# Re-staging of the attention front and output tail across the sixteen head slots on the tensor, scalar and vector engines

A Trainium2 kernel in raw Bass, reviewed for correctness before it was run.

## The reference

~~~python
import numpy as np
import jax
import jax.numpy as jnp
def _softmax(x, axis=-1):
    return jax.nn.softmax(x, axis=axis)
def _gelu(x):
    return jax.nn.gelu(x, approximate=True)
def _silu(x):
    return jax.nn.silu(x)
def _sigmoid(x):
    return jax.nn.sigmoid(x)
def _layernorm(x, axis=-1, eps=1e-5):
    m = jnp.mean(x, axis=axis, keepdims=True)
    v = jnp.var(x, axis=axis, keepdims=True)
    return (x - m) / jnp.sqrt(v + eps)
def _scatter_add(tgt, idx, src, axis=0):
    return tgt.at[idx].add(src)
def _segment_sum(src, seg, n):
    return jax.ops.segment_sum(src, seg, n)
kernel_name = 'mk_adj_resnorm_d1_adj_512_ba9077'
def setup_inputs(seed: int = 0):
    np.random.seed(seed)
    _w = jnp.asarray
    def _rec_inputs():
        import jax
        import jax.numpy as jnp
        _gk = jax.random.key(seed)
        x = 7.22e-05 + 1 * jax.random.normal(jax.random.fold_in(_gk, 1), (128, 64, 512), jnp.float32)
        _a = jax.random.bernoulli(jax.random.fold_in(_gk, 2), 0.125, (64, 64))
        _a = jnp.logical_or(_a, jnp.swapaxes(_a, -1, -2))
        _a = jnp.logical_or(_a, jnp.eye(64, dtype=bool))
        adj = _a.astype(jnp.int32)
        return x, adj
    x, adj = _rec_inputs()
    def _L0_gnn_setup():
        import jax, jax.numpy as jnp
        import numpy as np
        LEAKY_ALPHA = 0.01
        NEG_INF = -1000000000.0
        LN_EPS = 1e-05
        def _gat_heads(x, adj, W, a):
            O = W.shape[-1]
            Wh = jnp.einsum('bnf,hfo->bhno', x, W)
            f1 = jnp.einsum('bhno,ho->bhn', Wh, a[:, :O])
            f2 = jnp.einsum('bhno,ho->bhn', Wh, a[:, O:])
            e = f1[:, :, :, None] + f2[:, :, None, :]
            e = jnp.where(e > 0, e, LEAKY_ALPHA * e)
            e = jnp.where(adj[None, None] > 0, e, NEG_INF)
            attn = jax.nn.softmax(e, axis=-1)
            return jnp.einsum('bhnm,bhmo->bhno', attn, Wh)
        key = jax.random.key(seed)
        ks = jax.random.split(key, 10)
        B, N, F_in, F_hid, H, F_out, D_ff = (8, 2048, 512, 512, 4, 512, 512)
        s = 0.05
        return {'enc_inputs': jax.random.normal(ks[0], (B, N, F_in), jnp.float32), 'adj': jax.random.randint(ks[1], (N, N), 0, 2, jnp.int32), 'W_heads': jax.random.normal(ks[2], (H, F_in, F_hid), jnp.float32) * s, 'a_heads': jax.random.normal(ks[3], (H, 2 * F_hid), jnp.float32) * s, 'W_out': jax.random.normal(ks[4], (H * F_hid, F_out), jnp.float32) * s, 'a_out': jax.random.normal(ks[5], (2 * F_out,), jnp.float32) * s, 'w1': jax.random.normal(ks[6], (F_out, D_ff), jnp.float32) * s, 'b1': jnp.zeros((D_ff,), jnp.float32), 'w2': jax.random.normal(ks[7], (D_ff, F_out), jnp.float32) * s, 'b2': jnp.zeros((F_out,), jnp.float32), 'ln_gamma': jnp.ones((F_out,), jnp.float32), 'ln_beta': jnp.zeros((F_out,), jnp.float32)}
    _L0_gnn_all = _L0_gnn_setup()
    _L0_gnn_in = {k: v for k, v in _L0_gnn_all.items() if k in ('W_heads', 'a_heads', 'W_out', 'a_out', 'w1', 'b1', 'w2', 'b2', 'ln_gamma', 'ln_beta', )}
    del _L0_gnn_all
    return {
        "x": x,
        "adj": adj,
        "L0_gnn_W_heads": _L0_gnn_in["W_heads"],
        "L0_gnn_a_heads": _L0_gnn_in["a_heads"],
        "L0_gnn_W_out": _L0_gnn_in["W_out"],
        "L0_gnn_a_out": _L0_gnn_in["a_out"],
        "L0_gnn_w1": _L0_gnn_in["w1"],
        "L0_gnn_b1": _L0_gnn_in["b1"],
        "L0_gnn_w2": _L0_gnn_in["w2"],
        "L0_gnn_b2": _L0_gnn_in["b2"],
        "L0_gnn_ln_gamma": _L0_gnn_in["ln_gamma"],
        "L0_gnn_ln_beta": _L0_gnn_in["ln_beta"],
    }
def reference(x, adj, L0_gnn_W_heads, L0_gnn_a_heads, L0_gnn_W_out, L0_gnn_a_out, L0_gnn_w1, L0_gnn_b1, L0_gnn_w2, L0_gnn_b2, L0_gnn_ln_gamma, L0_gnn_ln_beta):
    import jax
    import jax.numpy as jnp
    def _L0_gnn_ref(enc_inputs, adj, W_heads, a_heads, W_out, a_out, w1, b1, w2, b2, ln_gamma, ln_beta):
        import jax, jax.numpy as jnp
        import numpy as np
        LEAKY_ALPHA = 0.01
        NEG_INF = -1000000000.0
        LN_EPS = 1e-05
        def _gat_heads(x, adj, W, a):
            O = W.shape[-1]
            Wh = jnp.einsum('bnf,hfo->bhno', x, W)
            f1 = jnp.einsum('bhno,ho->bhn', Wh, a[:, :O])
            f2 = jnp.einsum('bhno,ho->bhn', Wh, a[:, O:])
            e = f1[:, :, :, None] + f2[:, :, None, :]
            e = jnp.where(e > 0, e, LEAKY_ALPHA * e)
            e = jnp.where(adj[None, None] > 0, e, NEG_INF)
            attn = jax.nn.softmax(e, axis=-1)
            return jnp.einsum('bhnm,bhmo->bhno', attn, Wh)
        B, N, _ = enc_inputs.shape
        h = jax.nn.elu(_gat_heads(enc_inputs, adj, W_heads, a_heads))
        h = jnp.transpose(h, (0, 2, 1, 3)).reshape(B, N, -1)
        out = _gat_heads(h, adj, W_out[None], a_out[None])[:, 0]
        out = jax.nn.elu(out)
        ffn = jnp.maximum(out @ w1 + b1, 0.0) @ w2 + b2
        y = ffn + out
        mu = jnp.mean(y, axis=-1, keepdims=True)
        var = jnp.var(y, axis=-1, keepdims=True)
        return (y - mu) / jnp.sqrt(var + LN_EPS) * ln_gamma + ln_beta
    x = _layernorm(x + _L0_gnn_ref(x, adj, L0_gnn_W_heads, L0_gnn_a_heads, L0_gnn_W_out, L0_gnn_a_out, L0_gnn_w1, L0_gnn_b1, L0_gnn_w2, L0_gnn_b2, L0_gnn_ln_gamma, L0_gnn_ln_beta), axis=-1)
    return x
_drawn_inputs = setup_inputs
def setup_inputs(seed=0):
    import zlib
    import numpy as np
    out = dict(_drawn_inputs(seed))
    spreads = {'L0_gnn_b1': (0.0, 0.1),
     'L0_gnn_b2': (0.0, 0.1),
     'L0_gnn_ln_gamma': (1.0, 0.2),
     'L0_gnn_ln_beta': (0.0, 0.1)}
    factors = {}
    for name, (base, spread) in spreads.items():
        noise = np.random.default_rng([zlib.crc32(name.encode()), seed]).standard_normal(out[name].shape)
        drawn = base * np.exp(spread * noise) if base else spread * noise
        out[name] = jnp.asarray(drawn.astype(out[name].dtype))
    for name, factor in factors.items():
        out[name] = (out[name] * factor).astype(out[name].dtype)
    return out
~~~

## The kernel before

This version passed the check below.

Parts that the change does not touch are left out, as marked.

~~~python
from contextlib import ExitStack
import numpy as np
def build(nc, x, x_t, adj, w_heads, a_heads, w_out, a_out, w1, b1, w2, b2, gamma, beta, mid, out):
    import concourse.bass as bass
    from concourse import mybir
    F32, F32R = mybir.dt.float32, mybir.dt.float32r
    ALU, ACT = mybir.AluOpType, mybir.ActivationFunctionType
    AX = mybir.AxisListType.X
    P = 128
    N = adj.shape[0]
    NH, F, O = w_heads.shape
    FT = F // P
    OT = O // P
    CB = 4
    CP = CB // 2
    T = CB * N
    CHUNKS = x.shape[0] // T
    TILES = NH * OT
    GQ = FT * CP
    LAG = 3
    RING = LAG + 1
    ALPHA = 0.01
    MASKED, OPEN = -1.0e9, 3.0e38
    DT = w1.shape[1] // P
    EPS = 1e-5
# ... lines 26 to 29 left out
    with ExitStack() as ctx:
        def sb(name, shape, dt=F32):
            return ctx.enter_context(nc.sbuf_tensor(name, shape, dt))
        def sem(name):
            return ctx.enter_context(nc.semaphore(name))
        with nc.sbuf_tensor("wh_raw", [P, NH, FT, O], F32) as wh_raw, \
                nc.sbuf_tensor("wo_raw", [P, TILES, O], F32) as wo_raw:
            pass
        with ExitStack() as feed_forward:
            def sb_ff(name, shape, dt=F32):
                return feed_forward.enter_context(nc.sbuf_tensor(name, shape, dt))
            with nc.sbuf_tensor("w1_raw", [P, FT, DT * P], F32) as w1_raw, \
                    nc.sbuf_tensor("w2_raw", [P, DT, F], F32) as w2_raw:
# ... lines 43 to 67 left out
        with nc.sbuf_tensor("diag", [P, 2, CP, NH, N], F32R) as diag:
# ... lines 69 to 83 left out
        o_buf = sb("o_buf", [P, O])
        row_max = sb("row_max", [P, CP * NH])
        row_sum = sb("row_sum", [P, CP * NH])
        row_inv = sb("row_inv", [P, CP * NH])
# ... lines 88 to 99 left out
        with nc.sbuf_tensor("adj_i", [P, N], mybir.dt.int32) as adj_i:
            pass
        limit = sb("limit", [P, N])
        def bank(name):
            return ctx.enter_context(nc.psum_tensor(name, [P, 512], F32))
# ... lines 105 to 120 left out
        diag_done, spread_ps, scores_done, exps_done = (
            sem("diag_done"), sem("spread_ps"), sem("scores_done"), sem("exps_done"))
        attn_done, attn_t_ps, attn_t_hi_done, attn_t_lo_done = (
            sem("attn_done"), sem("attn_t_ps"), sem("attn_t_hi_done"), sem("attn_t_lo_done"))
        front_step = sem("front_step")
        g_ps, g_hi_done, g_lo_done = sem("g_ps"), sem("g_hi_done"), sem("g_lo_done")
        h_ps_done, h_exp, h_min, h_elu, h_hi_done, h_lo_done, t_done = (
# ... lines 128 to 150 left out
        block = ctx.enter_context(nc.Block())
        f2_hi, f2_lo = (s[:, :].rearrange("p (a h) -> p a h", a=CP) for s in (row_max, row_sum))
        attn_flat = attn[:, :, :, :, :].rearrange("p a h d n -> p (a h d n)")
        attn_g = attn[:, :, :, :, :].rearrange("p a h d n -> p (a h) d n")
        scores_g, attn_copy = attn_g[:, :, 0, :], attn_g[:, :, 1, :]
        HALF = TILES // 2
        a_all = wo_raw[:, HALF:HALF + 2 * NH, :]
        HEAD_TILES = NH * FT
# ... lines 159 to 161 left out
        LAST = CHUNKS - 1
        LAYERS_TILES, LAYERS_PAIRS = CHUNKS * TILES, CHUNKS * CP
        first_of = lambda c: isinstance(c, int) and c == 0
        def chunks(eng, iteration):
            iteration(0, 0, first=True, last=False)
            iteration(1, 1, first=False, last=False)
            with eng.Fori(1, CHUNKS // 2 - 1, 1) as i:
                iteration(i * 2, 0, first=False, last=False)
                iteration(i * 2 + 1, 1, first=False, last=False)
            iteration(CHUNKS - 2, 0, first=False, last=False)
            iteration(CHUNKS - 1, 1, first=False, last=True)
        @block.sync
        def _(sp):
# ... lines 175 to 262 left out
        def _(pe):
# ... lines 264 to 279 left out
            def transpose_attn(c, p):
                if p == 0:
                    pe.wait_ge(attn_done, c + 1)
                else:
                    pe.wait_ge(attn_t_lo_done, c * CP + p)
                for h in range(NH):
# ... lines 286 to 288 left out
            def gather(c, q):
# ... lines 290 to 299 left out
                for b in range(2):
                    to = g_banks[q % 4][:, b * T:(b + 1) * T]
                    xb = x_split[:, 2 * p + b, ft * P:(ft + 1) * P]
                    mm(to, xb, attn_t_hi[:, p, :, b * N:(b + 1) * N], start=True, stop=False)
                    last = mm(to, xb, attn_t_lo[:, p, :, b * N:(b + 1) * N], start=False, stop=True)
                last.then_inc(g_ps, 1)
            def head(c, v):
# ... lines 307 to 311 left out
                for ft in range(FT):
                    if v == 0:
                        pe.wait_ge(g_lo_done, c * GQ + max((ft + 1) * CP, 5))
                    w_hi = wh_hi[:, h, ft, ot * P:(ot + 1) * P]
                    w_lo = wh_lo[:, h, ft, ot * P:(ot + 1) * P]
# ... lines 317 to 333 left out
            def spread2(c, in_loop):
                pe.wait_ge(diag2_done, c + 1)
                if in_loop:
                    pe.wait_ge(g_lo_done, (c + 2) * GQ)
                else:
                    after(pe, o_elu, c * CP)
                mm(x_ps[1][:, 0:P], same_batch[:, :].bitcast(F32), attn2[:, :, :], start=True, stop=True)\
                    .then_inc(spread2_ps, 1)
            def transpose_attn2(c):
                pe.wait_ge(attn2_done, c + 1)
                for p in range(CP):
                    last = transpose(x_ps[1][:, p * P:(p + 1) * P], attn2_bd[:, p, :], ident[:, :])
                last.then_inc(attn2_t_ps, 1)
            def attend2(c, p):
                pe.wait_ge(t_lo_done, c * CP + p + 1)
                if p == 0:
                    pe.wait_ge(attn2_t_lo_done, c + 1)
                else:
                    pe.wait_ge(o_elu, c * CP + p)
                to = x_ps[1][:, :]
                mm(to, attn2_t_hi[:, p, :], t_hi[:, :], start=True, stop=False)
                mm(to, attn2_t_hi[:, p, :], t_lo[:, :], start=False, stop=False)
                mm(to, attn2_t_lo[:, p, :], t_hi[:, :], start=False, stop=True).then_inc(o_ps, 1)
            def iteration(c, par, first, last):
                second = isinstance(c, int) and c == 1
                for q in range(GQ):
                    if q in (0, 4) and not first:
                        add_out(c - 1, 1 - par, TILES - LAG + q // 4, second)
                    gather(c, q)
                if not first:
                    add_out(c - 1, 1 - par, TILES - 1, second)
                for v in range(TILES):
                    if first and v % OT == 0:
                        pe.wait_ge(wh_lo_done, FT * (v // OT + 1))
                    head(c, v)
                    if v >= LAG:
                        add_out(c, par, v - LAG, first)
                    if not first:
                        if v == 3:
                            spread2(c - 1, True)
                        if v == 9:
                            transpose_attn2(c - 1)
                        if v == 11:
                            attend2(c - 1, 0)
                        if v == 14:
                            attend2(c - 1, 1)
                    if not last:
                        if v == 1:
                            logits_of(c + 1)
                        if v == 6:
                            spread(c + 1)
                        if v == 11:
                            transpose_attn(c + 1, 0)
                        if v == 13:
                            transpose_attn(c + 1, 1)
            def transpose_o(c, par, turn, p):
                if p == 0:
                    pe.wait_ge(o_load[par], turn * 16)
                after(pe, ot_lo_done, c * CP + p)
                for ft in range(FT):
                    last = transpose(ot_ps[:, ft * P:(ft + 1) * P], o_in[:, par, p, ft * P:(ft + 1) * P],
                                     ident[:, :])
                last.then_inc(ot_ps_done, 1)
            def hidden(c, dt):
                if dt == 0:
                    pe.wait_ge(ot_lo_done, (c + 1) * CP)
                after(pe, hid_done, c * DT + dt - 1)
                to = hid_ps[dt % 2][:, 0:T]
                for ft in range(FT):
                    a, b = (w[:, ft, dt * P:(dt + 1) * P] for w in (w1_hi, w1_lo))
                    mm(to, a, ot_hi[:, ft, :], start=ft == 0, stop=False)
                    mm(to, a, ot_lo[:, ft, :], start=False, stop=False)
                    end = mm(to, b, ot_hi[:, ft, :], start=False, stop=ft == FT - 1)
                end.then_inc(hid_ps_done, 1)
            def result(c, p):
                after(pe, y_done, (c - 1) * CP + p + 1)
                if first_of(c):
                    pe.wait_ge(t_lo_done, LAST * CP)
                for dt in range(DT):
                    if p == 0:
                        pe.wait_ge(hid_lo_done, c * DT + dt + 1)
                    a, b = (s[:, dt, p * P:(p + 1) * P] for s in (hid_hi, hid_lo))
                    to = y_ps[p][:, :]
                    mm(to, a, w2_hi[:, dt, :], start=dt == 0, stop=False)
                    mm(to, a, w2_lo[:, dt, :], start=False, stop=False)
                    end = mm(to, b, w2_hi[:, dt, :], start=False, stop=dt == DT - 1)
                end.then_inc(y_ps_done, 1)
            def ff_iteration(c, par, last, next_turn):
# ... lines 422 to 454 left out
            ff_iteration(CHUNKS - 2, 0, False, CHUNKS // 2)
            ff_iteration(LAST, 1, True, None)
        @block.scalar
        def _(act):
# ... lines 459 to 472 left out
            def exps(c):
                act.wait_ge(scores_done, c + 1)
                act.activation(scores_g, scores_g, exp).then_inc(exps_done, 1)
            def attn_t_round(c, p):
                act.wait_ge(attn_t_ps, c * CP + p + 1)
                after(act, g_ps, c * GQ)
                act.activation(attn_t_hi[:, p, :, :].rearrange("p h n -> p (h n)"), x_ps[0][:, :], copy)\
                    .then_inc(attn_t_hi_done, 1)
            def exps2(c):
                act.wait_ge(scores2_done, c + 1)
                act.activation(attn2[:, :, :], attn2[:, :, :], exp).then_inc(exps2_done, 1)
            def attn2_t_round(c):
                act.wait_ge(attn2_t_ps, c + 1)
                after(act, o_ps, c * CP)
                act.activation(attn2_t_hi[:, :, :].rearrange("p a n -> p (a n)"), x_ps[1][:, 0:CP * P], copy)\
                    .then_inc(attn2_t_hi_done, 1)
            def t_round(c, par, p):
                if p == 0:
                    act.wait_ge(t_done, (c + 1) * TILES)
                after(act, o_ps, c * CP + p)
                act.activation(t_hi[:, :], t_ps[par][p][:, :], copy).then_inc(t_hi_done, 1)
            def out_exp(c, p):
                act.wait_ge(o_ps, c * CP + p + 1)
                act.wait_ge(logits2_done, c + 1)
                after(act, mid_out, (c * CP + p) * 16)
                act.activation(o_buf[:, :], x_ps[1][:, :], exp).then_inc(o_exp, 1)
            def iteration(c, par, first, last):
                for q in range(GQ):
                    g_round(c, q)
                for v in range(TILES):
                    act.wait_ge(h_ps_done, c * TILES + v + 1)
                    after(act, h_lo_done, c * TILES + v - 1)
                    act.activation(h_full[:, v % 2, :], h_ps[v % 2][:, 0:T], exp).then_inc(h_exp, 1)
                    if first:
                        wo_round(v)
                    else:
                        if v == 6:
                            exps2(c - 1)
                        if v == 10:
                            attn2_t_round(c - 1)
                            t_round(c - 1, 1 - par, 0)
                        if v == 12:
                            out_exp(c - 1, 0)
                            t_round(c - 1, 1 - par, 1)
                        if v == 15:
                            out_exp(c - 1, 1)
                    if not last:
                        if v in (1, 4, 7, 10):
                            x_round(c + 1, v // 3)
                        if v == 8:
                            exps(c + 1)
                        if v == 12:
                            attn_t_round(c + 1, 0)
                        if v == 14:
                            attn_t_round(c + 1, 1)
                    elif v >= TILES - FT:
                        weights_round(v - (TILES - FT))
                    act.wait_ge(h_elu, c * TILES + v + 1)
                    after(act, t_done, c * TILES + v - LAG)
                    act.activation(h_hi[:, v % RING, :], h_full[:, v % 2, :], copy).then_inc(h_hi_done, 1)
            def weights_round(ft):
                act.wait_ge(w_in, 32)
                act.activation(w1_hi[:, ft, :], w1_raw[:, ft, :], copy).then_inc(w_hi_done, 1)
                act.activation(w2_hi[:, ft, :], w2_raw[:, ft, :], copy).then_inc(w_hi_done, 1)
            def ot_round(c, p):
                act.wait_ge(ot_ps_done, c * CP + p + 1)
                after(act, hid_ps_done, c * DT)
                act.activation(ot_hi[:, :, p * P:(p + 1) * P],
                               ot_ps[:, :].rearrange("p (f n) -> p f n", f=FT), copy).then_inc(ot_hi_done, 1)
            def deviation(c, k, ready, done):
                act.wait_ge(ready, (c + 1) * CP)
                act.activation(std[:, k, :], moments[:, k, :, 1], ACT.Sqrt, bias=eps[:, :]).then_inc(done, 1)
            def ff_iteration(c, par, first, last):
                second = isinstance(c, int) and c == 1
                if second:
                    out_exp(LAST, 0)
                    t_round(LAST, LAST % 2, 1)
                for dt in range(DT):
                    if dt == 2:
                        if second:
                            out_exp(LAST, 1)
                        if not first:
                            deviation(c - 1, 0, mean_done, std_done)
                    act.wait_ge(hid_ps_done, c * DT + dt + 1)
                    after(act, hid_lo_done, c * DT + dt - 1)
                    act.activation(hid[:, dt % 2, :], hid_ps[dt % 2][:, 0:T], ACT.Relu, bias=b1_col[:, dt:dt + 1])\
                        .then_inc(hid_done, 1)
                    act.wait_ge(hid_done, c * DT + dt + 1)
# ... lines 561 to 567 left out
                if first:
                    attn2_t_round(LAST)
                    t_round(LAST, LAST % 2, 0)
                else:
                    deviation(c - 1, 1, mean2_done, std2_done)
                if not last:
                    ot_round(c + 1, 1)
            def wo_round(k):
                act.wait_ge(wo_in[k // HALF], 16)
                act.activation(wo_hi[:, k, :], wo_raw[:, k, :], copy).then_inc(wo_hi_done, 1)
            for h in range(NH):
                act.wait_ge(wh_in[h], 16)
                for ft in range(FT):
                    act.activation(wh_hi[:, h, ft, :], wh_raw[:, h, ft, :], copy).then_inc(wh_hi_done, 1)
                x_round(0, h)
            exps(0)
            attn_t_round(0, 0)
            attn_t_round(0, 1)
            chunks(act, iteration)
            for p in range(CP):
                ot_round(0, p)
            act.wait_ge(row_in, 64)
            act.wait_ge(eps_done, 1)
            chunks(act, ff_iteration)
            deviation(LAST, 0, mean_done, std_done)
            deviation(LAST, 1, mean2_done, std2_done)
        @block.vector
        def _(dve):
            tt, ts, stt = nc.vector.tensor_tensor, nc.vector.tensor_scalar, nc.vector.scalar_tensor_tensor
            def logits_out(c):
                dve.wait_ge(logits_ps, c + 1)
                after(dve, diag_done, c * 2)
                nc.vector.tensor_copy(logits[:, :, :].rearrange("p a k -> p (a k)"),
                                      x_ps[0][:, 0:CP * 2 * NH]).then_inc(f2_step, 1)
                f2 = logits[:, :, NH:2 * NH]
                dve.wait_ge(f2_step, c * 2 + 1)
                nc.vector.tensor_copy(f2_hi.bitcast(F32R), f2).then_inc(f2_step, 1)
                dve.wait_ge(f2_step, c * 2 + 2)
                tt(f2_lo, f2, f2_hi, ALU.subtract).then_inc(logits_sb, 1)
            def scores(c):
                dve.wait_ge(spread_ps, c + 1)
                dve.wait_ge(logits_sb, c + 1)
                spread_view = x_ps[0][:, :].rearrange("p (a h n) -> p a h n", a=CP, h=NH)
                f1 = logits[:, :, 0:NH].unsqueeze(3).to_broadcast([P, CP, NH, N])
                sc, base = scores_g, c * 6
                tt(attn[:, :, :, 0, :], spread_view, f1, ALU.add).then_inc(front_step, 1)
                dve.wait_ge(front_step, base + 1)
                stt(sc, sc, ALPHA, sc, ALU.mult, ALU.max).then_inc(front_step, 1)
                dve.wait_ge(front_step, base + 2)
                tt(sc, sc, limit[:, :].unsqueeze(1).to_broadcast([P, CP * NH, N]), ALU.min)\
                    .then_inc(front_step, 1)
                dve.wait_ge(front_step, base + 3)
                nc.vector.tensor_reduce(row_max[:, :], sc, AX, ALU.max).then_inc(front_step, 1)
                dve.wait_ge(front_step, base + 4)
                tt(sc, sc, row_max[:, :].unsqueeze(2).to_broadcast([P, CP * NH, N]), ALU.subtract)\
                    .then_inc(scores_done, 1)
            def normalise(c):
                base = c * 6 + 4
                dve.wait_ge(exps_done, c + 1)
                nc.vector.tensor_reduce(row_sum[:, :], scores_g, AX, ALU.add).then_inc(front_step, 1)
                dve.wait_ge(front_step, base + 1)
                nc.vector.reciprocal(row_inv[:, :], row_sum[:, :]).then_inc(front_step, 1)
                dve.wait_ge(front_step, base + 2)
                inv = row_inv[:, :].unsqueeze(2).to_broadcast([P, CP * NH, N])
                tt(attn_copy, scores_g, inv, ALU.mult)
                tt(scores_g, scores_g, inv, ALU.mult).then_inc(attn_done, 1)
            def attn_t_rest(c, p):
                dve.wait_ge(attn_t_hi_done, c * CP + p + 1)
                hi, lo = (s[:, p, :, :].rearrange("p h n -> p (h n)") for s in (attn_t_hi, attn_t_lo))
                tt(lo, x_ps[0][:, :], hi.bitcast(F32), ALU.subtract).then_inc(attn_t_lo_done, 1)
            def g_rest(c, q):
                ft, p = q // CP, q % CP
                dve.wait_ge(g_hi_done, c * GQ + q + 1)
                hi, lo = (s[:, :, ft, p * P:(p + 1) * P].rearrange("p h (b n) -> p b h n", b=2)
                          for s in (g_hi, g_lo))
                tt(lo, g_banks[q % 4][:, :].rearrange("p (b h n) -> p b h n", b=2, h=NH), hi.bitcast(F32),
                   ALU.subtract).then_inc(g_lo_done, 1)
            def logits2_of(c, par, p):
                if p == 0:
                    dve.wait_ge(t_done, (c + 1) * TILES)
                    dve.wait_ge(a_row_in, 16)
                    after(dve, mid_out, c * CP * 16)
                    after(dve, diag2_done, c)
                base = c * (2 * CP - 1 + 6)
                for k in (2 * p, 2 * p + 1):
                    j = k % 2
                    done, by = (logits2_done, 1) if k == 2 * CP - 1 else (tail_step, 1)
                    if k:
                        dve.wait_ge(tail_step, base + k)
                    nc.vector.tensor_tensor_reduce(
                        out=o_buf[:, :], in0=t_ps[par][p][:, :], in1=a_row[:, j, :], scale=1.0, scalar=0.0,
                        op0=ALU.mult, op1=ALU.add, accum_out=logits2[:, j, p:p + 1]).then_inc(done, by)
            def scores2(c):
                base = c * (2 * CP - 1 + 6) + 2 * CP - 1
                sc, flat = attn2[:, :, :], attn2[:, :, :].rearrange("p a n -> p (a n)")
                dve.wait_ge(spread2_ps, c + 1)
                dve.wait_ge(logits2_done, c + 1)
                tt(sc, x_ps[1][:, 0:P].rearrange("p (a n) -> p a n", a=CP),
                   logits2[:, 0, :].unsqueeze(2).to_broadcast([P, CP, N]), ALU.add).then_inc(tail_step, 1)
                dve.wait_ge(tail_step, base + 1)
                stt(flat, flat, ALPHA, flat, ALU.mult, ALU.max).then_inc(tail_step, 1)
                dve.wait_ge(tail_step, base + 2)
                tt(sc, sc, limit[:, :].unsqueeze(1).to_broadcast([P, CP, N]), ALU.min).then_inc(tail_step, 1)
                dve.wait_ge(tail_step, base + 3)
                nc.vector.tensor_reduce(row_max2[:, :], sc, AX, ALU.max).then_inc(tail_step, 1)
                dve.wait_ge(tail_step, base + 4)
                tt(sc, sc, row_max2[:, :].unsqueeze(2).to_broadcast([P, CP, N]), ALU.subtract)\
                    .then_inc(scores2_done, 1)
            def normalise2(c):
                base = c * (2 * CP - 1 + 6) + 2 * CP - 1 + 4
                dve.wait_ge(exps2_done, c + 1)
                nc.vector.tensor_reduce(row_sum2[:, :], attn2[:, :, :], AX, ALU.add).then_inc(tail_step, 1)
                dve.wait_ge(tail_step, base + 1)
                nc.vector.reciprocal(row_inv2[:, :], row_sum2[:, :]).then_inc(tail_step, 1)
                dve.wait_ge(tail_step, base + 2)
                for half in range(2):
                    rows = slice(half * N, (half + 1) * N)
                    last = tt(attn2_bd[rows, :, half * N:(half + 1) * N], attn2[rows, :, :],
                              row_inv2[rows, :].unsqueeze(2).to_broadcast([N, CP, N]), ALU.mult)
                last.then_inc(attn2_done, 1)
            def attn2_t_rest(c):
                dve.wait_ge(attn2_t_hi_done, c + 1)
                hi, lo = (s[:, :, :].rearrange("p a n -> p (a n)") for s in (attn2_t_hi, attn2_t_lo))
                tt(lo, x_ps[1][:, 0:CP * P], hi.bitcast(F32), ALU.subtract).then_inc(attn2_t_lo_done, 1)
            def t_rest(c, par, p):
                dve.wait_ge(t_hi_done, c * CP + p + 1)
                tt(t_lo[:, :], t_ps[par][p][:, :], t_hi[:, :].bitcast(F32), ALU.subtract)\
                    .then_inc(t_lo_done, 1)
            def out_elu(c, p):
                dve.wait_ge(o_exp, c * CP + p + 1)
                ts(o_buf[:, :], o_buf[:, :], 1.0, -1.0, ALU.min, ALU.add).then_inc(o_min, 1)
                dve.wait_ge(o_min, c * CP + p + 1)
                tt(o_buf[:, :], x_ps[1][:, :], o_buf[:, :], ALU.max).then_inc(o_elu, 1)
            def iteration(c, par, first, last):
                for q in range(GQ):
                    g_rest(c, q)
                for v in range(TILES):
                    dve.wait_ge(h_exp, c * TILES + v + 1)
                    full = h_full[:, v % 2, :]
                    ts(full, full, 1.0, -1.0, ALU.min, ALU.add).then_inc(h_min, 1)
                    dve.wait_ge(h_min, c * TILES + v + 1)
                    tt(full, h_ps[v % 2][:, 0:T], full, ALU.max).then_inc(h_elu, 1)
                    if first:
                        dve.wait_ge(wo_hi_done, v + 1)
                        tt(wo_lo[:, v, :], wo_raw[:, v, :], wo_hi[:, v, :].bitcast(F32), ALU.subtract)\
                            .then_inc(wo_lo_done, 1)
                    else:
                        if v < CP:
                            logits2_of(c - 1, 1 - par, v)
                        if v == 5:
                            scores2(c - 1)
                        if v == 7:
                            normalise2(c - 1)
                        if v == 10:
                            attn2_t_rest(c - 1)
                            t_rest(c - 1, 1 - par, 0)
                        if v == 12:
                            out_elu(c - 1, 0)
                            t_rest(c - 1, 1 - par, 1)
                        if v == 15:
                            out_elu(c - 1, 1)
                    if not last:
                        if v == 2:
                            logits_out(c + 1)
                        if v == 7:
                            scores(c + 1)
                        if v == 9:
                            normalise(c + 1)
                        if v == 12:
                            attn_t_rest(c + 1, 0)
                        if v == 14:
                            attn_t_rest(c + 1, 1)
                    elif v >= TILES - FT:
                        weights_rest(v - (TILES - FT))
            def weights_rest(ft):
                for k, (raw, hi, lo) in enumerate(((w1_raw, w1_hi, w1_lo), (w2_raw, w2_hi, w2_lo))):
                    dve.wait_ge(w_hi_done, 2 * ft + k + 1)
                    tt(lo[:, ft, :], raw[:, ft, :], hi[:, ft, :].bitcast(F32), ALU.subtract).then_inc(w_lo_done, 1)
            def ot_rest(c, p):
                dve.wait_ge(ot_hi_done, c * CP + p + 1)
                hi, lo = (s[:, :, p * P:(p + 1) * P] for s in (ot_hi, ot_lo))
                tt(lo, ot_ps[:, :].rearrange("p (f n) -> p f n", f=FT), hi.bitcast(F32), ALU.subtract)\
                    .then_inc(ot_lo_done, 1)
            def moments_of(c, k, source, step, ready):
                for p in range(CP):
                    dve.wait_ge(step, c * CP + p + 1)
                    nc.vector.bn_stats(stats[:, k, p, :], source[:, p, :]).then_inc(stats_done[k], 1)
                dve.wait_ge(stats_done[k], (c + 1) * CP)
                dve.sem_inc(aggr_turn, 1)
                for p in range(CP):
                    nc.vector.bn_aggr(moments[:, k, p, :], stats[:, k, p, :]).then_inc(ready, 1)
            def inverse(c, k, done):
                dve.wait_ge(done, c + 1)
                nc.vector.reciprocal(inv_std[:, k, :], std[:, k, :]).then_inc(inv_done[k], 1)
                dve.wait_ge(inv_done[k], c + 1)
            def norms(c, rest1, rest2):
                for p in range(CP):
                    dve.wait_ge(y_ps_done, c * CP + p + 1)
                    dve.wait_ge(ob_done, c * CP + p + 1)
                    tt(y[:, p, :], y_ps[p][:, :], ob[:, p, :], ALU.add).then_inc(y_done, 1)
                    if p == 0 and rest1:
                        ot_rest(c + 1, 1)
                if first_of(c):
                    out_elu(LAST, 0)
                    t_rest(LAST, LAST % 2, 1)
                moments_of(c, 0, y, y_done, mean_done)
                for p in range(CP):
                    dve.wait_ge(mean_done, c * CP + p + 1)
                    stt(z[:, p, :], y[:, p, :], moments[:, 0, p, 0:1], gamma_row[:, :], ALU.subtract,
                        ALU.mult).then_inc(scaled, 1)
                if first_of(c):
                    out_elu(LAST, 1)
                inverse(c, 0, std_done)
                for p in range(CP):
                    dve.wait_ge(xb_done, c * CP + p + 1)
                    dve.wait_ge(scaled, c * CP + p + 1)
                    stt(z[:, p, :], z[:, p, :], inv_std[:, 0, p:p + 1], xb[:, p, :], ALU.mult, ALU.add)\
                        .then_inc(z_done, 1)
                moments_of(c, 1, z, z_done, mean2_done)
# ... lines 787 to 789 left out
                for p in range(CP):
                    after(dve, store[p], c * 16)
                    dve.wait_ge(mean2_done, c * CP + p + 1)
                    ts(res[:, p, :], z[:, p, :], moments[:, 1, p, 0:1], inv_std[:, 1, p:p + 1],
                       ALU.subtract, ALU.mult).then_inc(res_done, 1)
            def ff_iteration(c, par, first, last):
                if first:
# ... lines 797 to 799 left out
                    attn2_t_rest(LAST)
                    t_rest(LAST, LAST % 2, 0)
                else:
                    norms(c - 1, True, not last)
            dve.wait_ge(adj_in, 32)
            ts(limit[:, :], adj_i[:, :], 0.0, OPEN, ALU.is_gt, ALU.mult).then_inc(limit_done, 1)
            dve.wait_ge(limit_done, 1)
            ts(limit[:, :], limit[:, :], MASKED, None, ALU.add).then_inc(limit_done, 1)
            dve.wait_ge(limit_done, 2)
            dve.wait_ge(const_done, 1)
            nc.vector.memset(attn2_bd[:, :, :], 0.0)
            for i in range(HEAD_TILES):
                h, ft = i // FT, i % FT
                dve.wait_ge(wh_in[h], 16)
                dve.wait_ge(a_heads_in[h], 16)
                for j in range(2):
                    after(dve, u_done, 2 * i + j - 1)
                    nc.vector.tensor_tensor_reduce(
                        out=h_ps[j][:, :], in0=wh_raw[:, h, ft, :], in1=a_all[:, 2 * h + j, :], scale=1.0, scalar=0.0,
                        op0=ALU.mult, op1=ALU.add, accum_out=u[:, ft, j * NH + h:j * NH + h + 1])\
                        .then_inc(u_done, 1)
            logits_out(0)
            scores(0)
            normalise(0)
            attn_t_rest(0, 0)
            attn_t_rest(0, 1)
            nc.vector.memset(eps[:, :], EPS).then_inc(eps_done, 1)
            chunks(dve, iteration)
            for p in range(CP):
# ... lines 829 to 835 left out
        def _(pool):
            tt = nc.gpsimd.tensor_tensor
            def x_rest(c, b):
                n = c * CB + b
                pool.wait_ge(x_hi_done, n + 1)
                rest = x_split[N:P, b, :]
                tt(rest, x_dup[N:P, :], rest.bitcast(F32), ALU.subtract).then_inc(x_lo_done, 1)
                pool.wait_ge(x_lo_done, n + 1)
            def diagonal(c):
                pool.wait_ge(logits_sb, c + 1)
                pool.wait_ge(logits_ps, c + 1)
                for k, part in enumerate((f2_hi, f2_lo)):
                    tt(diag[:, k, :, :, :], part.unsqueeze(3).to_broadcast([P, CP, NH, N]),
                       node_ident[:, :].unsqueeze(1).unsqueeze(1).to_broadcast([P, CP, NH, N]), ALU.mult)\
                        .then_inc(diag_done, 1)
            def diagonal2(c):
                pool.wait_ge(logits2_done, c + 1)
                after(pool, attn2_done, c)
                tt(attn2[:, :, :], logits2[:, 1, :].unsqueeze(2).to_broadcast([P, CP, N]),
                   node_ident[:, :].unsqueeze(1).to_broadcast([P, CP, N]), ALU.mult).then_inc(diag2_done, 1)
            def iteration(c, par, first, last):
                for v in range(TILES):
                    pool.wait_ge(h_hi_done, c * TILES + v + 1)
                    tt(h_lo[:, v % RING, :], h_full[:, v % 2, :], h_hi[:, v % RING, :].bitcast(F32),
                       ALU.subtract).then_inc(h_lo_done, 1)
                    if v == 1 and not first:
                        diagonal2(c - 1)
# ... lines 863 to 877 left out
            def ff_iteration(c, par, turn):
                for dt in range(DT):
                    pool.wait_ge(hid_hi_done, c * DT + dt + 1)
                    after(pool, y_ps_done, c * CP)
                    tt(hid_lo[:, dt, :], hid[:, dt % 2, :], hid_hi[:, dt, :].bitcast(F32), ALU.subtract)\
                        .then_inc(hid_lo_done, 1)
                    if first_of(c) and dt == 0:
# ... lines 885 to 893 left out
            pool.wait_ge(const_step, 4)
            tt(same_batch[:, :], in_batch, in_batch, ALU.mult).then_inc(const_step, 1)
            nc.gpsimd.affine_select(out=ident[:, :], in_=ident[:, :], compare_op=ALU.not_equal, fill=1.0,
                                    base=0, pattern=[[-1, P]], channel_multiplier=1)\
                .then_inc(const_step, 1)
            pool.wait_ge(const_step, 6)
            tt(node_ident[:, :], ident[:, 0:N], ident[:, N:P], ALU.add).then_inc(const_done, 1)
            pool.wait_ge(const_done, 1)
            for i in range(HEAD_TILES):
                h, ft = i // FT, i % FT
                pool.wait_ge(wh_hi_done, i + 1)
                pool.wait_ge(u_done, 2 * (i + 1))
                tt(wh_lo[:, h, ft, :], wh_raw[:, h, ft, :], wh_hi[:, h, ft, :].bitcast(F32), ALU.subtract)\
                    .then_inc(wh_lo_done, 1)
                if i == HEAD_TILES - FT - 1:
# ... lines 909 to 923 left out
_INS = ["x", "x_t", "adj", "w_heads", "a_heads", "w_out", "a_out", "w1", "b1", "w2", "b2", "gamma", "beta"]
def kernel(**inputs):
# ... lines 926 to 940 left out
    args = [nc.dram_tensor(f"in_{k}", arrays[f"in_{k}"].shape, mybir.dt.from_np(arrays[f"in_{k}"].dtype),
                           kind="ExternalInput").ap() for k in _INS]
    mid = nc.dram_tensor("mid", x.shape, mybir.dt.float32, kind="Internal").ap()
    out = nc.dram_tensor("out", x.shape, mybir.dt.float32, kind="ExternalOutput").ap()
# ... lines 945 to 948 left out
~~~

## The change

The change spreads the per-chunk side work more evenly over the `TILES` slots, so that no slot puts a long burst on one engine. The vector engine's `scores` and `normalise` are cut into single steps (`raw_scores`, `leaky`, `masked`, `highest`, `below_highest`, `sums_of`, `scaled_by`) placed in slots 5 to 10. The previous chunk's second attention moves about one slot earlier, and its first `t_round`/`t_rest` moves to slots 1 and 3. The next chunk's attention transposes move one slot later; arithmetic and semaphore totals are meant to stay the same.

~~~diff
--- before.py
+++ after.py
@@ -370,22 +370,22 @@
                         add_out(c, par, v - LAG, first)
                     if not first:
                         if v == 3:
                             spread2(c - 1, True)
-                        if v == 9:
+                        if v == 8:
                             transpose_attn2(c - 1)
-                        if v == 11:
+                        if v == 10:
                             attend2(c - 1, 0)
-                        if v == 14:
+                        if v == 13:
                             attend2(c - 1, 1)
                     if not last:
                         if v == 1:
                             logits_of(c + 1)
-                        if v == 6:
+                        if v == 5:
                             spread(c + 1)
-                        if v == 11:
+                        if v == 12:
                             transpose_attn(c + 1, 0)
-                        if v == 13:
+                        if v == 14:
                             transpose_attn(c + 1, 1)
             def transpose_o(c, par, turn, p):
                 if p == 0:
                     pe.wait_ge(o_load[par], turn * 16)
@@ -505,26 +505,27 @@
                     act.activation(h_full[:, v % 2, :], h_ps[v % 2][:, 0:T], exp).then_inc(h_exp, 1)
                     if first:
                         wo_round(v)
                     else:
-                        if v == 6:
+                        if v == 1:
+                            t_round(c - 1, 1 - par, 0)
+                        if v == 5:
                             exps2(c - 1)
-                        if v == 10:
+                        if v == 9:
                             attn2_t_round(c - 1)
-                            t_round(c - 1, 1 - par, 0)
-                        if v == 12:
+                        if v == 11:
+                            t_round(c - 1, 1 - par, 1)
                             out_exp(c - 1, 0)
-                            t_round(c - 1, 1 - par, 1)
-                        if v == 15:
+                        if v == 14:
                             out_exp(c - 1, 1)
                     if not last:
                         if v in (1, 4, 7, 10):
                             x_round(c + 1, v // 3)
                         if v == 8:
                             exps(c + 1)
-                        if v == 12:
+                        if v == 13:
                             attn_t_round(c + 1, 0)
-                        if v == 14:
+                        if v == 15:
                             attn_t_round(c + 1, 1)
                     elif v >= TILES - FT:
                         weights_round(v - (TILES - FT))
                     act.wait_ge(h_elu, c * TILES + v + 1)
@@ -603,35 +604,50 @@
                 dve.wait_ge(f2_step, c * 2 + 1)
                 nc.vector.tensor_copy(f2_hi.bitcast(F32R), f2).then_inc(f2_step, 1)
                 dve.wait_ge(f2_step, c * 2 + 2)
                 tt(f2_lo, f2, f2_hi, ALU.subtract).then_inc(logits_sb, 1)
-            def scores(c):
+            def raw_scores(c):
                 dve.wait_ge(spread_ps, c + 1)
                 dve.wait_ge(logits_sb, c + 1)
                 spread_view = x_ps[0][:, :].rearrange("p (a h n) -> p a h n", a=CP, h=NH)
                 f1 = logits[:, :, 0:NH].unsqueeze(3).to_broadcast([P, CP, NH, N])
-                sc, base = scores_g, c * 6
                 tt(attn[:, :, :, 0, :], spread_view, f1, ALU.add).then_inc(front_step, 1)
-                dve.wait_ge(front_step, base + 1)
-                stt(sc, sc, ALPHA, sc, ALU.mult, ALU.max).then_inc(front_step, 1)
-                dve.wait_ge(front_step, base + 2)
-                tt(sc, sc, limit[:, :].unsqueeze(1).to_broadcast([P, CP * NH, N]), ALU.min)\
+            def leaky(c):
+                dve.wait_ge(front_step, c * 6 + 1)
+                stt(scores_g, scores_g, ALPHA, scores_g, ALU.mult, ALU.max).then_inc(front_step, 1)
+            def masked(c):
+                dve.wait_ge(front_step, c * 6 + 2)
+                tt(scores_g, scores_g, limit[:, :].unsqueeze(1).to_broadcast([P, CP * NH, N]), ALU.min)\
                     .then_inc(front_step, 1)
-                dve.wait_ge(front_step, base + 3)
-                nc.vector.tensor_reduce(row_max[:, :], sc, AX, ALU.max).then_inc(front_step, 1)
-                dve.wait_ge(front_step, base + 4)
-                tt(sc, sc, row_max[:, :].unsqueeze(2).to_broadcast([P, CP * NH, N]), ALU.subtract)\
+            def highest(c):
+                dve.wait_ge(front_step, c * 6 + 3)
+                nc.vector.tensor_reduce(row_max[:, :], scores_g, AX, ALU.max).then_inc(front_step, 1)
+            def below_highest(c):
+                dve.wait_ge(front_step, c * 6 + 4)
+                tt(scores_g, scores_g, row_max[:, :].unsqueeze(2).to_broadcast([P, CP * NH, N]), ALU.subtract)\
                     .then_inc(scores_done, 1)
-            def normalise(c):
-                base = c * 6 + 4
+            def scores(c):
+                raw_scores(c)
+                leaky(c)
+                masked(c)
+                highest(c)
+                below_highest(c)
+            def sums_of(c):
                 dve.wait_ge(exps_done, c + 1)
                 nc.vector.tensor_reduce(row_sum[:, :], scores_g, AX, ALU.add).then_inc(front_step, 1)
-                dve.wait_ge(front_step, base + 1)
+                dve.wait_ge(front_step, c * 6 + 5)
                 nc.vector.reciprocal(row_inv[:, :], row_sum[:, :]).then_inc(front_step, 1)
-                dve.wait_ge(front_step, base + 2)
+            def scaled_by(c, copied):
+                dve.wait_ge(front_step, c * 6 + 6)
                 inv = row_inv[:, :].unsqueeze(2).to_broadcast([P, CP * NH, N])
-                tt(attn_copy, scores_g, inv, ALU.mult)
-                tt(scores_g, scores_g, inv, ALU.mult).then_inc(attn_done, 1)
+                if copied:
+                    tt(attn_copy, scores_g, inv, ALU.mult)
+                else:
+                    tt(scores_g, scores_g, inv, ALU.mult).then_inc(attn_done, 1)
+            def normalise(c):
+                sums_of(c)
+                scaled_by(c, True)
+                scaled_by(c, False)
             def attn_t_rest(c, p):
                 dve.wait_ge(attn_t_hi_done, c * CP + p + 1)
                 hi, lo = (s[:, p, :, :].rearrange("p h n -> p (h n)") for s in (attn_t_hi, attn_t_lo))
                 tt(lo, x_ps[0][:, :], hi.bitcast(F32), ALU.subtract).then_inc(attn_t_lo_done, 1)
@@ -713,30 +729,42 @@
                             .then_inc(wo_lo_done, 1)
                     else:
                         if v < CP:
                             logits2_of(c - 1, 1 - par, v)
-                        if v == 5:
+                        if v == 3:
+                            t_rest(c - 1, 1 - par, 0)
+                        if v == 4:
                             scores2(c - 1)
-                        if v == 7:
+                        if v == 6:
                             normalise2(c - 1)
-                        if v == 10:
+                        if v == 9:
                             attn2_t_rest(c - 1)
-                            t_rest(c - 1, 1 - par, 0)
+                        if v == 11:
+                            t_rest(c - 1, 1 - par, 1)
                         if v == 12:
                             out_elu(c - 1, 0)
-                            t_rest(c - 1, 1 - par, 1)
-                        if v == 15:
+                        if v == 14:
                             out_elu(c - 1, 1)
                     if not last:
                         if v == 2:
                             logits_out(c + 1)
+                        if v == 5:
+                            raw_scores(c + 1)
+                            leaky(c + 1)
+                        if v == 6:
+                            masked(c + 1)
                         if v == 7:
-                            scores(c + 1)
+                            highest(c + 1)
+                            below_highest(c + 1)
+                        if v == 8:
+                            sums_of(c + 1)
                         if v == 9:
-                            normalise(c + 1)
-                        if v == 12:
+                            scaled_by(c + 1, True)
+                        if v == 10:
+                            scaled_by(c + 1, False)
+                        if v == 13:
                             attn_t_rest(c + 1, 0)
-                        if v == 14:
+                        if v == 15:
                             attn_t_rest(c + 1, 1)
                     elif v >= TILES - FT:
                         weights_rest(v - (TILES - FT))
             def weights_rest(ft):
~~~

## The check

The check is the build for the chip, then a run in the instruction-level simulator with its race detector on. The run must end, and the outputs must be finite and agree with the reference within bounds. The ways it can end:

A. it passes
B. a data race: two accesses to the same memory (SBUF, PSUM or DRAM) that nothing orders, a PSUM bank conflict among them
C. a semaphore race: a wait that different increments can meet, or an increment or clear that is not ordered with a wait and can change what the wait sees
D. deadlock or hang: instructions wait on each other for ever, whether the build finds the cycle, the simulator stops, or the run times out
E. NaN or inf turns up in an output or on the way
F. wrong values: finite, but they differ from the reference by more than the check allows
G. a read of memory that was never written or still holds another tile's data, or an access out of bounds
H. the build refuses the kernel: no space, an operand or instruction that the hardware rules do not allow, or a check of the builder such as low-precision accumulation
I. the chip stops the program with an error

## The review, before the run

Here `TILES` is 16, `CP` 2, `GQ` 8 and `LAG` 3. Slot v of chunk c carries the tail of c-1 and the front of c+1.

**First `t_round`, now ACT slot 1 (least trusted).**
- Data: `act.wait_ge(t_done, (c + 1) * TILES)` is met, because PE issues `add_out(c - 1, ..., TILES - 1)` before `head(c, 0)`.
- `t_hi` reuse is held by `after(act, o_ps, c * CP + p)`, which covers both `attend2` calls of the chunk before. `t_lo` follows through `t_hi_done`.
- The same bank `t_ps[1 - par][0]` is read on DVE by `logits2_of(c - 1, 1 - par, 0)` in slot 0, after that slot's `h_elu`.
- ACT at slot 1 has waited only for `h_elu` of slot 0, so nothing orders the two reads. Formerly `attn2_t_round` stood first, and its chain went back through `logits2_done`.
- Both accesses are reads, so no value can change. The Trainium skill's PSUM page says two engines reading one bank and quadrant together also collide on silicon. Whether the race detector counts read against read is the main open point.

**`front_step` counts.**
- There are six increments per chunk, as before. The waits run `c*6+1` to `c*6+4` in the score steps, `c*6+5` before the reciprocal and `c*6+6` in `scaled_by`.
- The old `base = c*6+4` gave the same values. Only DVE increments this semaphore.

**`attn` and `row_max`.**
- `raw_scores` waits for `spread_ps`. PE issues that `spread` after the previous chunk's transposes, so overwriting `attn` is safe.
- `f2_hi`/`f2_lo` share `row_max`/`row_sum`. Pool has read them before `spread`, so `highest` and `sums_of` write later.
- `attn_copy` carries no increment, but it precedes the `attn_done` instruction on the same in-order engine, as before.

**`x_ps[0]`.** The order is spread (PE 5), `raw_scores` (DVE 5), transpose 0 (PE 12, `attn_done` from DVE 10), ACT 13, DVE 13, transpose 1 (PE 14, `attn_t_lo_done`), ACT 15, DVE 15. Each step waits for the one before.

**`x_ps[1]`.** The order is `spread2` (PE 3), `scores2` (DVE 4), `exps2` (ACT 5), `normalise2` (DVE 6), transposes (PE 8), ACT 9, DVE 9, `attend2` 0 (PE 10), `out_exp` (ACT 11), `out_elu` (DVE 12), `attend2` 1 (PE 13), ACT 14, DVE 14. `o_elu` guards the second `attend2`.

**`t_hi`/`t_lo` for the second half.** ACT slot 11 waits for `o_ps` of the first half, issued at PE 10. `t_rest` follows in DVE 11, and PE 13 consumes it.

**Deadlock.**
- Every awaited item above sits in the same or an earlier slot of its producer. Where ACT and DVE share a slot, DVE posts `h_elu` before it blocks, and ACT posts `h_exp` before it blocks.
- `spread` at PE slot 5 needs Pool's `diagonal(c + 1)`, whose slot is not shown. Slot 5 or earlier works. Slot 6 would cycle through `head(c, 6)`. Its input `logits_sb` is ready in DVE slot 2, so an early slot is likely.

**Overlays.**
- `diag` is 4 KiB per partition and its scope closes, so something shares its bytes.
- `attn` has exactly that size, and `raw_scores` waits for `spread_ps`, which fits.
- `t_hi` plus `t_lo` are also 4 KiB. If they were the overlay, writing them in slots 1 and 3 would clash with `diag`. `t_round` has no explicit wait of that kind, so this is less likely.

**Ends of the loop.**
- Chunk 0 skips the tail and the last chunk skips the front.
- The feed-forward phase still calls `t_round(LAST, ...)` in the same count order.
- The prologue's `scores(0)` and `normalise(0)` expand to the old sequence.

**Numerics and build.** Operands, dtypes and order of arithmetic are unchanged. No new tensors or instruction forms appear.

Chances: A 53%, B 34%, C 1%, D 5%, E 1%, F 3%, G 1%, H 1%, I 1%.

Forecast: A

## The result

The version failed with a data race.

~~~text
PsumBankConflict: PSUM bank conflict (core 0): Activation READ(t_ps00) and the earlier DVE READ(t_ps00) both use PSUM bank 0, partitions 0-31, and nothing orders them: the earlier instruction is DVE instruction #163 and engine Activation is only synchronized with DVE instructions through #162. Two engines may not access one 2048-byte PSUM bank within the same 32-partition quadrant at the same time, reads included and whether or not their bytes overlap (here partitions 0-127 on DVE and 0-127 on Activation): the bank is one single-ported RAM per partition and the hardware does not arbitrate. On trn2 the NEFF runs to completion and NRT reports TRAINIUM_NC_ERROR_TYPE_PSUM_COLLISION (NRT_EXEC_COMPLETED_WITH_ERR, code 1004), a colliding read can return corrupted data and a colliding Activation or DVE write is mostly dropped; measured for every pairing of a PE write, an Activation read or write and a DVE read or write in one block, clean across quadrants and across banks. Order the two with a semaphore wait, or put them on different banks. (neuron-cc's scheduler fences such pairs, in a pass concourse does not run; Tile serializes the accesses to each PSUM bank.)
Prior Instruction I-5382 : DVE TENSOR_TENSOR_REDUCE wait:S[a_row_in]>=16 out=[dt.float32@o_buf_set:[[512, 128], [1, 512]], dt.float32@logits2_set:[[4, 128], [1, 1]]] in=[dt.float32@t_ps00_set:[[512, 128], [1, 512]], dt.float32@a_row_set:[[1024, 128], [1, 512]], 0, 1] isa_opcode=174 verify=True op_name=TENSOR_TENSOR_REDUCE rd1_en=True subdim=0 shape=CustomDveShape.TTSS imm2=0.0 row=1 perf_max=0 stateful=False 
Current Instruction I-3923 : ACT Activation wait:S[t_done]>=16 out=[dt.float32r@t_hi_set:[[512, 128], [1, 512]]] in=[dt.float32@t_ps00_set:[[512, 128], [1, 512]], 0, 1, 0] func=ActivationFunctionType.Copy  update:S[t_hi_done]++1
~~~

## The repair

A later version passed the same check. Against the failing version:

~~~diff
--- before.py
+++ after.py
@@ -500,19 +500,20 @@
                 for q in range(GQ):
                     g_round(c, q)
                 for v in range(TILES):
                     act.wait_ge(h_ps_done, c * TILES + v + 1)
                     after(act, h_lo_done, c * TILES + v - 1)
                     act.activation(h_full[:, v % 2, :], h_ps[v % 2][:, 0:T], exp).then_inc(h_exp, 1)
                     if first:
                         wo_round(v)
                     else:
-                        if v == 1:
+                        if v == 2:
+                            act.wait_ge(logits2_done, c)
                             t_round(c - 1, 1 - par, 0)
                         if v == 5:
                             exps2(c - 1)
                         if v == 9:
                             attn2_t_round(c - 1)
                         if v == 11:
                             t_round(c - 1, 1 - par, 1)
                             out_exp(c - 1, 0)
                         if v == 14:
~~~

## Why

**The lines.** In the failing version ACT does, in slot 1 of each chunk that has a tail:

- `if v == 1:` / `t_round(c - 1, 1 - par, 0)`

`t_round` copies `t_ps[par][p][:, :]` into `t_hi`. DVE reads the same bank in slot 0, through `if v < CP: logits2_of(c - 1, 1 - par, v)`. Its `tensor_tensor_reduce` takes `in0=t_ps[par][p][:, :]`, twice for each `p`.

**Order of events.** The ACT instruction in the message waits for `S[t_done]>=16`. That is `(c + 1) * TILES` with argument 0, so the tail of chunk 0 runs inside chunk 1, the first chunk with a tail. Its bank is `t_ps00`.

The DVE instruction carries `wait:S[a_row_in]>=16`. That wait is taken only under `if p == 0`, and the second reduction begins with a wait on `tail_step`. So this is the first reduction of slot 0.

DVE posts `h_elu` for slot 0 first and only then starts `logits2_of`. ACT ends slot 0 with `act.wait_ge(h_elu, c * TILES + v + 1)` and the `h_hi` copy, runs the slot 1 `exp` and reaches `t_round`. There it waits for `t_done`, which comes from the producer side, and in later chunks also for `o_ps`, which guards reuse of `t_hi`. Neither says anything of the DVE reads.

ACT is therefore ordered behind DVE only up to the `h_elu` operation. This fits the message: the reduction is #163, and ACT is "only synchronized with DVE instructions through #162". The second reduction of slot 0 is unordered in the same way; the run names only the first pair.

**Why the earlier version passed.** There `attn2_t_round(c - 1)` stood directly before this `t_round`, in slot 10. It waits for `attn2_t_ps`, which leads back through `attn2_done` and `normalise2` to `scores2`. That runs on DVE after `logits2_of`. ACT's `h_elu` waits of slots 1 to 9 also came before it and, by the checker's reckoning, gave the same order. The move to slot 1 dropped both and put nothing in their place. The second `t_round`, in slot 11, still follows `attn2_t_round` in slot 9 and keeps the order.

**The repair.** It makes two changes:

- `act.wait_ge(logits2_done, c)` is a direct order. `logits2_done` rises once per chunk, on the last of the four reductions, when `k == 2 * CP - 1`. The value `c` therefore means that all reductions of chunk `c - 1` have finished. This is a true cure: the two reads can no longer overlap.
- `if v == 2:` replaces `if v == 1:`. By slot 2 ACT has also waited for the `h_elu` of slot 1, which DVE issues after both reductions on this bank. By the checker's reckoning in instruction numbers, the move alone should order the pair too (not run).

The wait without the move also looks sufficient, and free of a deadlock. ACT posts the slot 1 `h_exp` before it would block, so DVE can get through the slot 1 `logits2_of` (not run). ACT would then stand idle for those reductions. Which of the two lines is strictly needed is not settled, since only both together were run.

The other moved slots, the split of `scores` and `normalise` and the shifted transposes are unchanged by the repair as printed. They have nothing to do with this fault.

## On a chip

Yes, if the two reads overlap in time: the Trainium skill's page "PSUM — Partial Sum Buffer" reports that a ScalarE read against a VectorE read on one bank and quadrant raises `PSUM_COLLISION` with status 1004, and that colliding readers mostly get wrong data. Here that could put wrong values into `t_hi`, into `logits2` or into both. Nothing shown measures whether the two instructions overlap on the chip in this kernel.

## The review in hindsight

The review found the cause exactly and then chose A, giving B 34%. It named ACT's slot 1 `t_round`, the slot 0 `logits2_of` on the same bank, the fact that ACT had waited only for the slot 0 `h_elu`, and the lost order through `attn2_t_round`.

The step that went wrong is "Both accesses are reads, so no value can change." That is the rule for ordinary memory, and it was carried over to PSUM. The PSUM page of the Trainium skill, which the next sentence of the review cites, says that colliding reads return wrong data. The harm was therefore already known.

What was left, "Whether the race detector counts read against read is the main open point", was settled in favour of passing without a reason. The kernel gave no ground for leniency, as the version before kept this very pair ordered. Once it was clear that nothing orders two engines on one bank, B was the forecast that followed.

The remaining steps, such as the `front_step` counts and the `x_ps` chains, were not contradicted by the run.

## What to carry to other kernels

When work moves to an earlier slot, list every other engine that touches its PSUM banks and find the wait that orders each pair; the old order may have come through waits in steps that the moved one now runs ahead of. Count reads against reads in PSUM: two engines reading one bank and quadrant with no order between them is a conflict, not a harmless share. A wait on the producer (`t_done`) does not order two consumers of the same bank, so give the later consumer a wait on the earlier one's completion.
